# A change to a kernel

A Trainium2 kernel in raw Bass. Each change is traced through the code before it is run; then its result is given, and at the end why.

## The inputs

From the reference program:

~~~python
kernel_name = 'mk_audio_tower_d1_tok_audfeat512_r4_549df8'
~~~

The reference program's inputs, by name, type and shape:

~~~text
x: float32 [32, 1024, 48]
L0_tok_chan_w: float32 [64, 8]
L0_tok_chan_b: float32 [64, 8]
L0_tok_conv_w: float32 [128, 512, 8]
L0_tok_marker: float32 [128]
L0_attn_qkv_w: float32 [384, 128]
L0_attn_qkv_b: float32 [384]
L0_attn_out_w: float32 [128, 128]
L0_attn_out_b: float32 [128]
L0_ffn_Wg: float32 [128, 8]
L0_ffn_bg: float32 [8]
L0_ffn_W1: float32 [8, 128, 128]
L0_ffn_b1: float32 [8, 128]
L0_ffn_W2: float32 [8, 128, 128]
L0_ffn_b2: float32 [8, 128]
~~~

## The kernel

This version passes the check below. Parts that the changes do not touch are left out, as marked.

~~~python
from contextlib import ExitStack
import numpy as np
import concourse.bass as bass
from concourse import mybir
ALU = mybir.AluOpType
ACT = mybir.ActivationFunctionType
F32 = mybir.dt.float32
F32R = mybir.dt.float32r
AX = mybir.AxisListType
P = 128
BATCH, T_RAW, CHANS = 32, 1024, 48
PATCH, PER_CHAN, MAX_CHANS = 8, 8, 64
TOKENS = T_RAW // PATCH
HID = 128
HEADS, HD = 8, 16
EXPERTS = 8
KCH = PATCH * CHANS // P
GB = 4
GROUPS = BATCH // GB
GT = GB * TOKENS
TILES = BATCH + 1
MT = BATCH
EPS = 1e-5
SCALE = HD ** -0.5
XSLOTS = 4
COLS = {}
def _columns():
    at = 0
    for name, n in (("wg", EXPERTS), ("pe", HID), ("cos", TOKENS), ("sin", TOKENS), ("ident", P), ("headmask", HEADS),
# ... lines 30 to 33 left out
        COLS[name] = (at, n)
        at += n
    return at
NCOLS = _columns()
def audio_tower_kernel(nc, xt, convw, consts, wqkv, wo, w1, w2, b2bd, out):
    parts_dram = nc.dram_tensor("parts_dram", [GROUPS, 2, HEADS, 2, HD, GT], F32).ap()
    km_dram = nc.dram_tensor("km_dram", [HEADS, HD], F32).ap()
    ctx = ExitStack()
    with ctx:
        def sb(name, shape, dt=F32):
            return ctx.enter_context(nc.sbuf_tensor(name, shape, dt))
# ... lines 45 to 47 left out
        def const(name):
            at, n = COLS[name]
            return cst[:, at:at + n]
# ... lines 51 to 53 left out
        ones = sb("ones", [P, P])
        pe_bias = sb("pe_bias", [P, HID])
        x_sb = sb("x_sb", [P, XSLOTS, KCH, GT])
        h = sb("h", [P, TILES, HID])
        stats = sb("stats", [P, TILES, 6])
        ln_tmp = sb("ln_tmp", [P, 6, TILES])
        rstd = sb("rstd", [P, TILES])
# ... lines 61 to 67 stand in the diff
        rope_a = sb("rope_a", [P, 2, GB, TOKENS])
        rope_b = sb("rope_b", [P, 2, GB, TOKENS])
        q32 = sb("q32", [P, GB, TOKENS])
        k_all = sb("k_all", [P, BATCH, TOKENS])
# ... lines 72 to 80 stand in the diff
        negm = [sb(f"negm{s}", [P, P], F32R) for s in range(2)]
        probs = sb("probs", [P, 2, HEADS, TOKENS])
        pmk = sb("pmk", [P, 2, TOKENS])
        pmk_hid = sb("pmk_hid", [P, 2, TOKENS], F32R)
        pmk_parts = sb("pmk_parts", [P, 2, TOKENS], F32R)
        attT = sb("attT", [P, 2, GB, 2, TOKENS])
# ... lines 87 to 90 left out
        km_rows = sb("km_rows", [P, HEADS // 2])
        km_hid = sb("km_hid", [P, HEADS // 2], F32R)
        km_parts = sb("km_parts", [P, HEADS // 2], F32R)
        km_stack = sb("km_stack", [P, HEADS // 2, P], F32R)
        qm_shift = sb("qm_shift", [P, 2 * 120 + HEADS])
        vm_heads, bv_wide = cbw[:, 0, :], cbw[:, 1, :]
        qm_tiled = cbw[:, 2, :].rearrange("p (a h) -> p a h", h=HEADS)
        vm_row = sb("vm_row", [1, HID])
        vm_hid = sb("vm_hid", [P, HID], F32R)
        vm_parts = sb("vm_parts", [P, HID], F32R)
        one_parts = sb("one_parts", [P, HID], F32R)
        mq = sb("mq", [P, 2, 4])
        attT_m = sb("attT_m", [P, BATCH])
        conv_flat = conv_sb[:, :, :, :].rearrange("p a b c -> p (a b c)")
# ... lines 105 to 111 stand in the diff
        pmm = x_flat[0:1, 7 * P:9 * P].rearrange("p (a n) -> p a n", a=2)
        pmqT = x_flat[:, 3 * P:5 * P].rearrange("p (a n) -> p a n", a=2)
        mq_sel = x_flat[:, 5 * P:5 * P + BATCH * HEADS].rearrange("p (b h) -> p b h", b=BATCH)
        TE = TILES * EXPERTS
        at = TILES * P
        logits = x_flat[:, at:at + TE].rearrange("p (n e) -> p n e", n=TILES)
        gate = x_flat[:, at + TE:at + 2 * TE].rearrange("p (n e) -> p n e", n=TILES)
        gt = x_flat[:, at + 2 * TE:at + 6 * TE].rearrange("p (a n e) -> p a n e", a=4, n=TILES)
        gs = x_flat[:, at + 6 * TE:at + 7 * TE].rearrange("p (a n) -> p a n", a=8)
        hid = probs[:, :, :, :].rearrange("p a b c -> p a (b c)")[:, :, 0:GT]
        wgrp = pe_bias[:, 0:2 * GB * EXPERTS].rearrange("p (s n) -> p s n", s=2)
        wgrpT = sb("wgrpT", [P, P])
        banks = ctx.enter_context(nc.psum_tensor("banks", [P, 8, 512], F32))
        def bank(n, k=1):
            return banks[:, n:n + k, :].rearrange("p a b -> p (a b)")
# ... lines 127 to 130 left out
        x_in = [sem(f"x_in{s}") for s in range(XSLOTS)]
# ... lines 132 to 155 left out
        ready = {k: sem(f"{k}_ready") for k in ("xnT", "q", "qp", "k", "kp", "v", "smk", "out")}
        taken = {k: sem(f"{k}_taken") for k in ("xnT", "q", "qp", "k", "kp", "v", "smk", "out")}
# ... lines 158 to 160 left out
        ident_r_done = sem("ident_r_done")
# ... lines 162 to 165 left out
        rec_done = sem("rec_done")
# ... lines 167 to 174 left out
        pv_done = sem("pv_done")
        norm_done = sem("norm_done")
# ... lines 177 to 212 left out
        def _(sp):
            sp.dma_start(cst[:, :], consts).then_inc(consts_in, 16)
            sp.dma_start(conv_sb[:, :, :, :], convw).then_inc(conv_in, 16)
            for g in range(XSLOTS):
                sp.dma_start(x_sb[:, g, :, :], xt[g]).then_inc(x_in[g], 16)
            sp.dma_start(wqkv_sb[:, :, :], wqkv).then_inc(weights_in, 16)
            sp.dma_start(wo_sb[:, :], wo).then_inc(weights_in, 16)
            for g in range(XSLOTS, GROUPS):
                sp.wait_ge(tok_done, g - XSLOTS + 1)
                sp.dma_start(x_sb[:, g - XSLOTS, :, :], xt[g]).then_inc(x_in[g - XSLOTS], 16)
# ... lines 223 to 227 left out
            def put(which, g):
                for part in range(2):
                    dst = parts_dram[bass.ds(g, 1), which].rearrange("g h a d n -> g a h d n")[0, part]
                    sp.dma_start(dst, split[:, 2 * which + part, :].bitcast(F32)).then_inc(parts_out[which], 16)
# ... lines 232 to 276 left out
            def ahead(g, s):
# ... lines 278 to 284 left out
            def store(g):
                sp.wait_ge(y_taken, (g + 1) * EXPERTS)
                sp.dma_start(out[bass.ds(g * GB, GB), 1:TOKENS + 1, :].rearrange("b t c -> t b c"),
# ... lines 288 to 294 left out
        def _(pool):
            def hold(signal, value):
                pool.wait_ge(signal, value)
                if not isinstance(value, int):
                    pool.sem_inc(pool_held, 1)
            for s in range(2):
                pool.memset(q_stack[s][:, :, :, :].bitcast(F32), 0.0).then_inc(pool_memsets, 1)
            def stage_a(g, s, first):
                hold(xn_done, g + 1)
                if first:
                    pool.wait_ge(marker_set, 1)
                pool.tensor_tensor(h[:, bass.ds(g * GB, GB), :], h[:, bass.ds(g * GB, GB), :],
                                   obias[:, :].rearrange("p (a n) -> p a n", a=1).to_broadcast([P, GB, HID]),
                                   ALU.add).then_inc(h_biased, 1)
                for which, halves in ((0, ("q", "qp")), (1, ("k", "kp"))):
# ... lines 310 to 313 left out
                    hold(taken[halves[0]], g + 1)
                    hold(taken[halves[1]], g + 1)
                    if which == 0 and (not isinstance(g, int) or g >= 1):
                        hold(ready["smk"], g)
# ... lines 318 to 320 left out
                    if not isinstance(g, int) or g >= 1:
# ... lines 322 to 325 left out
                if not isinstance(g, int) or g >= 1:
                    keep_v(g - 1, 1 - s)
            def keep_v(g, s):
                hold(taken["v"], g + 1)
                pool.tensor_copy(v_all[:, bass.ds(g * GB, GB), :], v_fix[:, s]).then_inc(v_kept, 1)
# ... lines 331 to 336 left out
            def keep(g, s):
                hold(x2t_taken, g + 1)
                pool.tensor_copy(x2T[:, bass.ds(g * GT, GT)], xnT[:, s, :]).then_inc(x2_kept, 1)
# ... lines 340 to 343 left out
            pool.tensor_copy(x2T[:, GROUPS * GT:], xnT[:, 0, 0:P]).then_inc(x2_kept, 1)
            pool.wait_ge(gate_done, 1)
            def regroup(g, s):
                if not isinstance(g, int):
# ... lines 348 to 350 left out
            regroup(0, 0)
            regroup(1, 1)
            with pool.Fori(2, GROUPS - 1, 2) as g:
                regroup(g, 0)
                regroup(g + 1, 1)
# ... lines 356 to 363 stand in the diff
            root(1)
            def take_xnT(g, s):
                act.wait_ge(ready["xnT"], g + 1)
                nc.scalar.copy(xnT[:, s, :], bank(6)).then_inc(taken["xnT"], 1)
            def take_v(g, s):
                act.wait_ge(ready["v"], g + 1)
                if not isinstance(g, int) or g >= 2:
                    act.wait_ge(v_kept, g - 1)
                nc.scalar.copy(v_fix[:, s], bank(7).rearrange("p (b n) -> p b n", b=GB)).then_inc(taken["v"], 1)
            def take_smk(g):
                act.wait_ge(ready["smk"], g + 1)
                nc.scalar.copy(smk_sb[:, bass.ds(g * GB, GB), :], bank(7).rearrange("p (b n) -> p b n", b=GB)[:, :, 0:HEADS]
                               ).then_inc(taken["smk"], 1)
            def exps(n, b, late):
                act.wait_ge(scored, n + 1)
                if late:
# ... lines 380 to 386 stand in the diff
                                     scale=SCALE).then_inc(exp_done, 1)
            def step(g, s):
                static = isinstance(g, int)
                for b in range(GB):
# ... lines 391 to 403 stand in the diff
            for half in range(2):
                act.wait_ge(mq_max, half + 1)
                nc.scalar.activation(pmq[:, half, :], bank(6 + half)[:, 0:P + 1], ACT.Exp,
                                     bias=mq[:, half, 1:2], scale=SCALE,
                                     accum_out=mq[:, half, 2:3]).then_inc(mq_exp, 1)
            root(2)
            def take_x2(g, s):
                act.wait_ge(x2t_ready, g + 1)
                if not isinstance(g, int) or g >= 2:
                    act.wait_ge(x2_kept, g - 1)
                    act.wait_ge(logits_ready, g - 1)
                nc.scalar.copy(xnT[:, s, :], bank(s)).then_inc(x2t_taken, 1)
# ... lines 416 to 423 left out
            nc.scalar.copy(xnT[:, 0, 0:P], bank(0)[:, 0:P]).then_inc(x2t_taken, 1)
            act.wait_ge(gap_done, 1)
            nc.scalar.activation(gs[:, 3, :], gs[:, 2, :], ACT.Exp).then_inc(gap_exp, 1)
            def gelu(n, e, cols, late):
                act.wait_ge(hid_ready, n + 1)
                if late:
                    act.wait_ge(y_ready, n - 1)
                at, _ = COLS["b1"]
                nc.scalar.activation(hid[:, e % 2, 0:cols], bank(e % 2)[:, 0:cols], ACT.Gelu,
                                     bias=cst[:, at + e:at + e + 1]).then_inc(gelu_done, 1)
            def experts(g, first=False):
                for e in range(EXPERTS):
                    gelu(g * EXPERTS + e, e, GT, not first or e >= 2)
                    if e == 1:
                        act.wait_ge(wT_ready, g + 1)
                        if not first:
                            act.wait_ge(b2_ready, g)
                        nc.scalar.copy(wgrpT[0:GB * EXPERTS, :],
# ... lines 442 to 445 left out
            for e in range(EXPERTS):
                gelu(GROUPS * EXPERTS + e, e, BATCH, True)
                if e == 1:
                    act.wait_ge(wT_ready, GROUPS + 1)
                    act.wait_ge(b2_ready, GROUPS)
                    nc.scalar.copy(wgrpT[0:EXPERTS, 0:BATCH],
                                   bank(5)[0:EXPERTS, 0:BATCH]).then_inc(wT_taken, 1)
        @block.vector
        def _(dve):
            v = nc.vector
            links = [0]
            def link(ins):
                links[0] += 1
                ins.then_inc(dve_chain, 1)
                dve.wait_ge(dve_chain, links[0])
            v.memset(ones[:, :], 1.0).then_inc(h_done, 1)
            v.memset(km_pad[:, :], 0.0).then_inc(taken["out"], 1)
            v.memset(qm_shift[:, :], 0.0).then_inc(h_done, 1)
            v.memset(wgrpT[:, :], 0.0)
# ... lines 465 to 472 stand in the diff
            dve.wait_ge(conv_in, 16)
            for table, acc in (("cb", cbw), ("cw", weff)):
                at, _ = COLS[table]
                for d in range(PER_CHAN):
                    for j in range(KCH):
                        c = at + j * PER_CHAN + d
# ... lines 479 to 481 left out
                        else:
                            ins = v.scalar_tensor_tensor(out=acc[:, j, :], in0=conv_sb[:, j, d, :], scalar=w,
                                                         in1=acc[:, j, :], op0=ALU.mult, op1=ALU.add)
                    if d < PER_CHAN - 1:
                        link(ins)
                ins.then_inc(weff_done, 1)
            dve.wait_ge(bias_sum, 1)
            v.tensor_tensor(pe_bias[:, :], bank(2)[:, 0:HID], const("pe"), ALU.add).then_inc(pe_bias_done, 1)
            dve.wait_ge(pe_bias_done, 1)
            at, _ = COLS["marker"]
            link(v.tensor_copy(h[0:BATCH, MT, :], cst[0:BATCH, at:at + HID]))
            link(v.bn_stats(stats[:, MT, :], h[:, MT, :]))
            def grp(t, g):
                return t[:, bass.ds(g * GB, GB), :]
            def tok(g, s):
                dve.wait_ge(tok_done, g + 1)
                v.tensor_tensor(grp(h, g), bank(s).rearrange("p (b n) -> p b n", b=GB),
                                pe_bias[:, :].rearrange("p (a n) -> p a n", a=1).to_broadcast([P, GB, HID]),
# ... lines 500 to 509 left out
            def layernorm_scales():
# ... lines 511 to 514 left out
                link(v.tensor_tensor(t[2], se, so, ALU.add))
                link(v.tensor_tensor(t[3], t[1], t[1], ALU.mult))
                link(v.scalar_tensor_tensor(out=t[1], in0=t[3], scalar=float(HID) / 4, in1=t[2],
# ... lines 518 to 521 left out
                link(v.reciprocal(rstd[:, :], t[5]))
                link(v.scalar_tensor_tensor(out=shift[:, :], in0=t[0], scalar=-0.5, in1=rstd[:, :],
# ... lines 524 to 533 left out
            v.tensor_scalar(bv_wide[:, :], ones[:, :], cst[:, bias_at + 4:bias_at + 5], None,
# ... lines 535 to 540 left out
            v.tensor_scalar(km_pad[:, :].rearrange("p (a n) -> p a n", a=4)[:, :, 0:HEADS],
                            const("headmask").rearrange("p (a h) -> p a h", a=1).to_broadcast([P, 4, HEADS]),
                            qm[:, 1:2], None, ALU.mult)
            v.tensor_scalar(qm_shift[:, 120:120 + HEADS], const("headmask"), qm[:, 0:1], None, ALU.mult)
            v.tensor_scalar(qm_tiled[:, :, :],
                            const("headmask").rearrange("p (a h) -> p a h", a=1).to_broadcast([P, 16, HEADS]),
                            qm[:, 0:1], None, ALU.mult)
            v.tensor_copy(vm_row[:, :], bank(3)[0:1, 128:256])
            at, _ = COLS["low_key"]
            low_key = cst[:, at:at + 1]
            link(v.tensor_tensor(vm_heads[:, :], bank(3)[:, 128:256], const("headrows"), ALU.mult))
            v.scalar_tensor_tensor(out=one_parts[:, :], in0=const("headrows"), scalar=low_key,
                                   in1=const("headrows"), op0=ALU.mult, op1=ALU.subtract)
            link(v.tensor_scalar(vm_hid[:, :], vm_heads[:, :], low_key, None, ALU.mult))
            v.tensor_tensor(vm_parts[:, :], vm_hid[:, :], vm_heads[:, :], ALU.subtract)
            at, _ = COLS["parity"]
            for e in range(2):
                v.tensor_scalar(wo_head[:, e, :], wo_sb[:, :], cst[:, at + e:at + e + 1], None, ALU.mult)
            v.tensor_tensor(obias[:, :], bank(3)[:, 256:384], const("ob"), ALU.add).then_inc(marker_set, 1)
            dve.wait_ge(marker_set, 1)
            v.tensor_tensor(h[0:BATCH, MT, :], h[0:BATCH, MT, :], obias[0:BATCH, :], ALU.add)
            def make_xn(g, s):
                if not isinstance(g, int) or g >= 2:
                    dve.wait_ge(ready["xnT"], g - 1)
                for b in range(GB):
                    ins = normalize(xn[:, s, b, :], g * GB + b)
                ins.then_inc(xn_done, 1)
            def take(name, g):
                c = ("q", "qp", "k", "kp").index(name)
                bank_of = {"q": 7, "qp": 6, "k": 7, "kp": 6}[name]
                table = const("cos" if c % 2 == 0 else "sin")
                dst = (rope_a if c % 2 == 0 else rope_b)[:, c // 2]
                dve.wait_ge(ready[name], g + 1)
                if not isinstance(g, int) or g >= 1:
                    dve.wait_ge(rope_summed, 2 * g - 1 + c // 2)
                v.scalar_tensor_tensor(out=dst, in0=bank(bank_of).rearrange("p (b t) -> p b t", b=GB),
                                       scalar=cst[:, bias_at + c:bias_at + c + 1],
                                       in1=table.rearrange("p (a t) -> p a t", a=1).to_broadcast([P, GB, TOKENS]),
                                       op0=ALU.add, op1=ALU.mult).then_inc(taken[name], 1)
            def negmax_of(n, b, s, smk_ready, late):
                dve.wait_ge(max_scored, n + 1)
                v.tensor_reduce(negmax[:, b % 2, :], bank(0, 2).rearrange("p (h t) -> p h t", h=HEADS),
                                AX.X, ALU.max, negate=True).then_inc(row_max, 1)
                dve.wait_ge(row_max, n + 1)
                if smk_ready is not None:
                    dve.wait_ge(taken["smk"], smk_ready)
                if late:
                    dve.wait_ge(scored, n - 1)
                wide = [t.rearrange("p (a h) -> p a h", a=1).to_broadcast([P, 4, HEADS])
                        for t in (smk_sb[:, bass.ds(n, 1), :].rearrange("p a h -> p (a h)"),
                                  negmax[:, b % 2, :])]
                v.scalar_tensor_tensor(out=negm[b % 2][:, :].rearrange("p (a n) -> p a n", a=4)[:, :, 0:HEADS],
                                       in0=wide[0], scalar=-1.0, in1=wide[1], op0=ALU.mult, op1=ALU.min
                                       ).then_inc(negm_done, 1)
            def split_pmk(n, b):
                dve.wait_ge(exp_done, n + 1)
                v.tensor_tensor(pmk_parts[:, b % 2, :], pmk_hid[:, b % 2, :], pmk[:, b % 2, :], ALU.subtract
                                ).then_inc(pmk_split, 1)
# ... lines 599 to 607 stand in the diff
                dve.wait_ge(h_biased, g + 1)
                v.tensor_tensor(grp(h, g), bank(6).rearrange("p (b n) -> p b n", b=GB), grp(h, g),
                                ALU.add).then_inc(taken["out"], 1)
                dve.wait_ge(taken["out"], g + 2)
                for b in range(GB):
                    ins = v.bn_stats(stats[:, bass.ds(g * GB + b, 1), :].rearrange("p a n -> p (a n)"),
                                     h[:, bass.ds(g * GB + b, 1), :].rearrange("p a n -> p (a n)"))
                ins.then_inc(stats_done, 1)
            def stack_km():
                dve.wait_ge(km_in, 8 * 16)
                low, _ = COLS["low_row"]
                at, _ = COLS["row_parity"]
                link(v.tensor_scalar(km_hid[:, :], km_rows[:, :], cst[:, low:low + 1], None, ALU.mult))
                link(v.tensor_tensor(km_parts[:, :], km_rows[:, :], km_hid[:, :], ALU.subtract))
                for r in range(HEADS // 2):
                    ins = v.tensor_scalar(
                        km_stack[:, r, :].rearrange("p (a n) -> p a n", a=4)[:, :, 2 * r:2 * r + 2],
                        cst[:, at:at + 2].rearrange("p (a e) -> p a e", a=1).to_broadcast([P, 4, 2]),
                        km_parts[:, r:r + 1].bitcast(F32), None, ALU.mult)
                ins.then_inc(km_stacked, 1)
            make_xn(0, 0)
            make_xn(1, 1)
            for name in ("q", "qp", "k", "kp"):
                take(name, 0)
            make_xn(2, 0)
            for name in ("q", "qp", "k", "kp"):
                take(name, 1)
            stack_km()
            negmax_of(0, 0, 0, 1, False)
            negmax_of(1, 1, 0, None, False)
            def dve_step(g, s):
                static = isinstance(g, int)
                first = static and g == 0
# ... lines 641 to 672 stand in the diff
            for half in range(2):
                dve.wait_ge(mq_step, half + 1)
                link(v.tensor_reduce(mq[:, half, 0:1], bank(6 + half)[:, 0:P + 1], AX.X, ALU.max))
                v.tensor_scalar(mq[:, half, 1:2], mq[:, half, 0:1], -SCALE, None,
                                ALU.mult).then_inc(mq_max, 1)
            for half in range(2):
                dve.wait_ge(mq_exp, half + 1)
                link(v.reciprocal(mq[:, half, 3:4], mq[:, half, 2:3]))
# ... lines 681 to 687 left out
            link(v.tensor_tensor(mq_sel[:, :, :],
                                 bank(6)[:, 0:BATCH * HEADS].rearrange("p (b h) -> p b h", b=BATCH),
                                 const("headmask").rearrange("p (a h) -> p a h", a=1)
                                 .to_broadcast([P, BATCH, HEADS]), ALU.mult))
            v.tensor_reduce(attT_m[:, :], mq_sel[:, :, :], AX.X, ALU.add).then_inc(mq_att, 1)
            dve.wait_ge(mq_step, 5)
            link(v.tensor_tensor(h[0:BATCH, MT, :], bank(7)[0:BATCH, 0:HID], h[0:BATCH, MT, :], ALU.add))
            link(v.bn_stats(stats[:, MT, :], h[:, MT, :]))
            dve.wait_ge(stats_done, 2 * GROUPS)
            layernorm_scales()
            def x2(g, s):
                if not isinstance(g, int) or g >= 2:
# ... lines 700 to 703 left out
            def take_logits(g, s, n=GB):
                dve.wait_ge(logits_ready, g + 1)
                at, _ = COLS["bg"]
                v.tensor_tensor(logits[:, bass.ds(g * GB, n), :],
                                bank(2 + s)[:, 0:n * P].rearrange("p (b e) -> p b e", b=n)[:, :, 0:EXPERTS],
                                const("bg").rearrange("p (a e) -> p a e", a=1).to_broadcast([P, n, EXPERTS]),
# ... lines 710 to 723 left out
            def wide(t):
                return t.rearrange("p (n a) -> p n a", a=1).to_broadcast([P, TILES, EXPERTS])
            rank = const("rank").rearrange("p (a e) -> p a e", a=1).to_broadcast([P, TILES, EXPERTS])
            def best(scores, top, pick, tmp):
                link(v.tensor_reduce(top, scores, AX.X, ALU.max))
                link(v.tensor_tensor(tmp, scores, wide(top), ALU.is_equal))
                link(v.tensor_tensor(tmp, tmp, rank, ALU.mult))
                link(v.tensor_reduce(gs[:, 7, :], tmp, AX.X, ALU.max))
                link(v.tensor_tensor(pick, tmp, wide(gs[:, 7, :]), ALU.is_equal))
            best(logits[:, :, :], gs[:, 0, :], gt[:, 0], gt[:, 2])
            link(v.scalar_tensor_tensor(out=gt[:, 3], in0=gt[:, 0], scalar=-3.0e38, in1=logits[:, :, :],
# ... lines 735 to 738 left out
            link(v.tensor_scalar(gs[:, 4, :], gs[:, 3, :], 1.0, None, ALU.add))
            link(v.reciprocal(gs[:, 5, :], gs[:, 4, :]))
            link(v.tensor_tensor(gs[:, 6, :], gs[:, 5, :], gs[:, 3, :], ALU.mult))
            v.tensor_tensor(gt[:, 2], gt[:, 0], wide(gs[:, 5, :]), ALU.mult)
            link(v.tensor_tensor(gt[:, 3], gt[:, 1], wide(gs[:, 6, :]), ALU.mult))
            v.tensor_tensor(gate[:, :, :], gt[:, 2], gt[:, 3], ALU.add).then_inc(gate_done, 1)
            dve.wait_ge(gate_done, 1)
            def add_y(m, e, g, tiles, rows):
                dve.wait_ge(y_ready, m + 1)
                for b in range(tiles):
                    t = h[0:rows, bass.ds(g * GB + b, 1), :].rearrange("p a n -> p (a n)")
                    w = gate[0:rows, bass.ds(g * GB + b, 1), e]
                    ins = v.scalar_tensor_tensor(out=t, in0=bank(2 + e % 2)[0:rows, b * P:b * P + P],
# ... lines 752 to 767 left out
        def _(pe):
            mm = nc.tensor.matmul
# ... lines 770 to 772 left out
            for j in range(KCH):
                ins = mm(bank(2)[:, 0:HID], ones[:, :], cbw[:, j, :], start=(j == 0), stop=(j == KCH - 1))
            ins.then_inc(bias_sum, 1)
            pe.wait_ge(weff_done, 2)
            def tok(g, slot, landed):
                pe.wait_ge(x_in[slot], landed)
                pe.wait_ge(h_done, g + 1)
                for b in range(GB):
                    for j in range(KCH):
                        ins = mm(bank(slot % 2)[:, b * P:(b + 1) * P], x_sb[:, slot, j, b * P:(b + 1) * P],
                                 weff[:, j, :], start=(j == 0), stop=(j == KCH - 1))
                ins.then_inc(tok_done, 1)
            with pe.Fori(0, GROUPS - XSLOTS + 1, XSLOTS) as g:
                for slot in range(XSLOTS):
                    tok(g + slot, slot, g * (16 // XSLOTS) + 16)
            ident = const("ident")
            pe.wait_ge(setup_xn, 1)
            nc.tensor.transpose(bank(3)[:, 0:P], xn[:, 1, 0, :], ident).then_inc(setup_ready, 1)
            pe.wait_ge(setup_taken, 2)
            pe.wait_ge(weights_in, 32)
            mm(bank(3)[:, 0:1], wqkv_sb[:, 0, :], xnT_m[:, 0:1], start=True, stop=True)
            mm(bank(3)[:, 1:2], wqkv_sb[:, 2, :], xnT_m[:, 0:1], start=True, stop=True)
            mm(bank(3)[:, 128:256], xnT_m[:, 0:1].to_broadcast([P, P]), wqkv_sb[:, 4, :], start=True, stop=True)
            mm(bank(3)[:, 256:384], bv_wide[:, :], wo_sb[:, :], start=True, stop=True).then_inc(setup_ready, 1)
            def transposes(g, s):
                pe.wait_ge(xn_done, g + 1)
                if not isinstance(g, int) or g >= 1:
                    pe.wait_ge(taken["kp"], g)
                if not isinstance(g, int) or g >= 3:
                    pe.wait_ge(taken["out"], g - 2)
# ... lines 803 to 827 stand in the diff
                             start=True, stop=True)
                ins.then_inc(ready["smk"], 1)
            def project_out(g, s, last=False):
                pe.wait_ge(norm_done, (g + 1) * GB)
                if not last:
                    pe.wait_ge(taken["kp"], g + 4)
                else:
                    pe.wait_ge(taken["out"], g + 1)
                for b in range(GB):
                    for e in range(2):
                        ins = mm(bank(6)[:, b * P:(b + 1) * P], attT[:, s, b, e, :], wo_head[:, e, :],
                                 start=(e == 0), stop=(e == 1))
                ins.then_inc(ready["out"], 1)
            def score_max(n, b, s, landed):
                if landed is not None:
                    pe.wait_ge(q_stacked[s], landed[0])
# ... lines 844 to 892 stand in the diff
                    return 16 * NQ * (g // 2 + 1), 16 * NK * (g // 2 + 1)
                return (g - s) * (8 * NQ) + 16 * NQ, (g - s) * (8 * NK) + 16 * NK
            pe.wait_ge(ident_r_done, 1)
            pe.wait_ge(marker_set, 1)
            for g in range(2):
# ... lines 898 to 908 stand in the diff
            def step(g, s):
                static = isinstance(g, int)
                first = static and g == 0
# ... lines 912 to 946 stand in the diff
            pe.wait_ge(taken["out"], GROUPS + 1)
            for half in range(2):
                for b in range(16):
                    mm(bank(6 + half)[:, 0:P], qm_shift[:, 120 - HEADS * b:248 - HEADS * b],
                       k_all[:, 16 * half + b, :], start=(b == 0), stop=(b == 15))
                mm(bank(6 + half)[:, P:P + 1], qm_tiled[:, :, :].rearrange("p a h -> p (a h)"), qm[:, 1:2],
                   start=True, stop=True).then_inc(mq_step, 1)
            pe.wait_ge(norm_done, BATCH)
            for half in range(2):
                pe.wait_ge(mq_norm, half + 1)
                nc.tensor.transpose(bank(4)[:, half * P:(half + 1) * P], pmq[:, half, 0:P], ident)
                ins = mm(bank(5)[0:1, half * P:(half + 1) * P], pmq[:, half, P:P + 1], ident,
# ... lines 959 to 962 left out
            mm(bank(6)[:, 0:BATCH * HEADS], vm_row[:, :], pmm[:, :, :].rearrange("p a n -> p (a n)"),
               start=True, stop=False, skip_group_check=True)
            for b in range(BATCH):
                ins = mm(bank(6)[:, b * HEADS:(b + 1) * HEADS], v_all[:, b, :],
                         pmqT[:, :, :].rearrange("p a n -> p (a n)")[:, b * HEADS:(b + 1) * HEADS],
                         start=False, stop=(b == BATCH - 1), skip_group_check=True)
            ins.then_inc(mq_step, 1)
            pe.wait_ge(mq_att, 1)
            mm(bank(7)[0:BATCH, 0:HID], attT_m[:, :], wo_sb[:, :], start=True, stop=True).then_inc(mq_step, 1)
            def x2(g, s):
                pe.wait_ge(x2n_done, g + 1)
                if not isinstance(g, int) or g >= 2:
                    pe.wait_ge(x2t_taken, g - 1)
                for b in range(GB):
                    ins = nc.tensor.transpose(bank(s)[:, b * P:(b + 1) * P], xn[:, s, b, :], ident)
                ins.then_inc(x2t_ready, 1)
            wg_at, _ = COLS["wg"]
            def gate_logits(g, s, tiles=GB):
                pe.wait_ge(x2t_taken, g + 1)
                if not isinstance(g, int) or g >= 1:
                    pe.wait_ge(logits_taken, g)
                for b in range(tiles):
                    ins = mm(bank(2 + s)[:, b * P:(b + 1) * P], xnT[:, s, b * P:(b + 1) * P],
# ... lines 986 to 997 left out
            nc.tensor.transpose(bank(0)[:, 0:P], xn[:, 0, 0, :], ident).then_inc(x2t_ready, 1)
# ... lines 999 to 1003 left out
            def hidden(n, e, g, cols, late):
                if late:
                    pe.wait_ge(gelu_done, n - 1)
                mm(bank(e % 2)[:, 0:cols], w1_sb[:, e, :], x2T[:, bass.ds(g * GT, cols)], start=True,
                   stop=True).then_inc(hid_ready, 1)
            def expert_out(n, e, tiles, rows, late):
                pe.wait_ge(gelu_done, n + 1)
                if late:
                    pe.wait_ge(y_taken, n - 1)
                for b in range(tiles):
                    ins = mm(bank(2 + e % 2)[0:rows, b * P:(b + 1) * P], hid[:, e % 2, b * P:b * P + rows],
                             w2_sb[:, e, :], start=True, stop=True)
                ins.then_inc(y_ready, 1)
            def gates_up(g, s, tiles, rows, late):
# ... lines 1018 to 1022 left out
                idn = ident if tiles == GB else cst[0:BATCH, COLS["ident"][0]:COLS["ident"][0] + BATCH]
                mm(bank(5)[0:tiles * EXPERTS, 0:rows], src, idn, start=True, stop=True).then_inc(wT_ready, 1)
# ... lines 1025 to 1110 left out
~~~

## The check

Each version is built for the chip and then run in the instruction-level simulator with its race detector on. The run must end, and the outputs must be finite and agree with the reference within bounds. A version can fail by a data race, a semaphore race, a deadlock, NaN or inf, wrong values, a read of memory that it has not written, or a refusal by the build. The simulator fills memory that was never written with NaN and refuses most reads of bytes that still belong to an earlier tile.

## Change 1, to the kernel above

~~~diff
--- before.py
+++ after.py
@@ -61,7 +61,8 @@
         shift = sb("shift", [P, TILES])
         wqkv_sb = sb("wqkv_sb", [P, 5, HID])
         wo_sb = sb("wo_sb", [P, HID])
-        ident_r = sb("ident_r", [P, 3, P], F32R)
+        ident_r = sb("ident_r", [P, P], F32R)
+        ones_head = sb("ones_head", [P, 2, 32])
         xn = sb("xn", [P, 2, GB, HID])
         xnT = sb("xnT", [P, 2, GT])
         xnT_m = sb("xnT_m", [P, 1])
@@ -72,9 +73,7 @@
         v_all = sb("v_all", [P, BATCH, HID])
         split = sb("split", [P, 4, GT], F32R)
         q_stack = [sb(f"q_stack{s}", [P, HEADS, GB, TOKENS], F32R) for s in range(2)]
-        KB = HEADS // 2 * GB
-        k_zeros = [sb(f"k_stack{s}", [P, KB + 2, TOKENS], F32R) for s in range(2)]
-        k_stack = [t[:, 1:KB + 1, :].rearrange("p (r b) t -> p r b t", b=GB) for t in k_zeros]
+        k_stack = [sb(f"k_stack{s}", [P, HEADS // 2, GB, TOKENS], F32R) for s in range(2)]
         v_fix = sb("v_fix", [P, 2, GB, HID])
         smk_sb = sb("smk_sb", [P, BATCH, HEADS])
         negmax = sb("negmax", [P, 2, HEADS])
@@ -105,7 +104,7 @@
         w1_sb = conv_flat[:, 0:EXPERTS * HID].rearrange("p (e n) -> p e n", e=EXPERTS)
         w2_sb = conv_flat[:, EXPERTS * HID:2 * EXPERTS * HID].rearrange("p (e n) -> p e n", e=EXPERTS)
         b2_sb = conv_flat[:, 2 * EXPERTS * HID:(2 * EXPERTS + GB) * HID].rearrange("p (b n) -> p b n", b=GB)
-        rec = x_sb[:, XSLOTS - 1, 0, :].rearrange("p (s n) -> p s n", s=2)
+        rec = x_sb[:, XSLOTS - 1, 0, 0:2 * TOKENS].rearrange("p (s n) -> p s n", s=2)
         x_flat = x_sb[:, :, :, :].rearrange("p a b c -> p (a b c)")
         x2T = x_flat[:, 0:TILES * P]
         pmq = x_flat[:, 0:2 * (P + 1)].rearrange("p (a n) -> p a n", a=2)
@@ -356,8 +355,7 @@
         @block.scalar
         def _(act):
             act.wait_ge(consts_in, 16)
-            act.wait_ge(memsets_done, 1)
-            nc.scalar.copy(ident_r[:, 1, :], const("ident")).then_inc(ident_r_done, 1)
+            nc.scalar.copy(ident_r[:, :], const("ident")).then_inc(ident_r_done, 1)
             def root(n):
                 act.wait_ge(var_done, n)
                 nc.scalar.activation(ln_tmp[:, 5, :], ln_tmp[:, 4, :], ACT.Sqrt).then_inc(std_done, 1)
@@ -380,7 +378,7 @@
                     act.wait_ge(pv_done, n - 1)
                 nc.scalar.activation(probs[:, b % 2].rearrange("p h t -> p (h t)"), bank(2, 2),
                                      ACT.Exp, scale=SCALE)
-                mk = bank(4 + b % 2)[:, 256:384]
+                mk = bank(4 + b % 2)[:, 384:512]
                 nc.scalar.activation(pmk[:, b % 2, :], mk, ACT.Exp, scale=SCALE)
                 at, _ = COLS["hide_high"]
                 nc.scalar.activation(pmk_hid[:, b % 2, :], mk, ACT.Exp, bias=cst[:, at:at + 1],
@@ -391,13 +389,13 @@
                     exps(g * GB + b, b, not static or g * GB + b >= 2)
                     if b == 0 and not (static and g + 2 >= GROUPS):
                         take_xnT(g + 2, s)
-                    if b == 1 and not (static and g + 1 >= GROUPS):
+                    if b == 0 and not (static and g + 1 >= GROUPS):
                         take_v(g + 1, 1 - s)
-                    if b == 2 and not (static and g + 2 >= GROUPS):
+                    if b == 3 and not (static and g + 2 >= GROUPS):
                         take_smk(g + 2)
             take_xnT(0, 0)
+            take_smk(0)
             take_v(0, 0)
-            take_smk(0)
             take_xnT(1, 1)
             take_smk(1)
             groups(act, step)
@@ -465,8 +463,9 @@
             v.memset(km_stack[:, :, :].bitcast(F32), 0.0)
             for s in range(2):
                 v.memset(negm[s][:, :].bitcast(F32), 0.0)
-                v.memset(k_zeros[s][:, 0:KB + 2:KB + 1, :].bitcast(F32), 0.0)
-            v.memset(ident_r[:, 0:3:2, :].bitcast(F32), 0.0)
+            link(v.memset(ones_head[:, :, :], 0.0))
+            for e in range(2):
+                v.memset(ones_head[:, e, HD * e:HD * e + HD], 1.0)
             v.memset(h[:, MT, :], 0.0).then_inc(memsets_done, 1)
             dve.wait_ge(memsets_done, 1)
             dve.wait_ge(consts_in, 16)
@@ -599,9 +598,10 @@
             def norm(n, b, s):
                 dve.wait_ge(pv_done, n + 1)
                 od = bank(4 + b % 2)
-                v.reciprocal(rec[:, b % 2, :], od[:, 256:512]).then_inc(rec_done, 1)
+                v.reciprocal(rec[:, b % 2, :], od[:, 256:384]).then_inc(rec_done, 1)
                 dve.wait_ge(rec_done, n + 1)
-                v.tensor_tensor(attT[:, s, b].rearrange("p e t -> p (e t)"), od[:, 0:256], rec[:, b % 2, :],
+                v.tensor_tensor(attT[:, s, b], od[:, 0:256].rearrange("p (e t) -> p e t", e=2),
+                                rec[:, b % 2:b % 2 + 1, :].to_broadcast([P, 2, TOKENS]),
                                 ALU.mult).then_inc(norm_done, 1)
             def take_out(g):
                 dve.wait_ge(ready["out"], g + 1)
@@ -641,32 +641,31 @@
                 ahead = not (static and g + 2 >= GROUPS)
                 last = static and g == GROUPS - 1
                 n = g * GB
+                if not first:
+                    norm(n - 1, GB - 1, 1 - s)
+                split_pmk(n, 0)
                 negmax_of(n + 2, 2, s, None, True)
-                split_pmk(n, 0)
+                if not (static and g + 3 >= GROUPS):
+                    make_xn(g + 3, 1 - s)
+                norm(n, 0, s)
+                split_pmk(n + 1, 1)
+                negmax_of(n + 3, 3, s, None, True)
                 if ahead:
                     take("q", g + 2)
-                if not first:
-                    norm(n - 1, GB - 1, 1 - s)
-                if ahead:
                     take("qp", g + 2)
-                    take("k", g + 2)
-                negmax_of(n + 3, 3, s, None, True)
-                split_pmk(n + 1, 1)
-                if ahead:
-                    take("kp", g + 2)
-                norm(n, 0, s)
+                norm(n + 1, 1, s)
+                split_pmk(n + 2, 2)
                 if not last:
                     negmax_of(n + 4, 0, 1 - s, g + 2, True)
-                split_pmk(n + 2, 2)
+                if ahead:
+                    take("k", g + 2)
+                    take("kp", g + 2)
+                norm(n + 2, 2, s)
+                split_pmk(n + 3, 3)
+                if not last:
+                    negmax_of(n + 5, 1, 1 - s, None, True)
                 if not first:
                     take_out(g - 1)
-                norm(n + 1, 1, s)
-                if not last:
-                    negmax_of(n + 5, 1, 1 - s, None, True)
-                split_pmk(n + 3, 3)
-                norm(n + 2, 2, s)
-                if not (static and g + 3 >= GROUPS):
-                    make_xn(g + 3, 1 - s)
             groups(dve, dve_step)
             norm(BATCH - 1, 3, 1)
             take_out(GROUPS - 1)
@@ -803,25 +802,24 @@
                 for b in range(GB):
                     ins = nc.tensor.transpose(bank(6)[:, b * P:(b + 1) * P], xn[:, s, b, :], ident)
                 ins.then_inc(ready["xnT"], 1)
-            AFTER = {"q": "smk", "qp": "xnT", "k": "q", "kp": "qp"}
             def project(name, g, s):
-                if name != "q":
-                    pe.wait_ge(taken[AFTER[name]], g + 1)
-                else:
+                if name in ("q", "qp"):
                     pe.wait_ge(taken["xnT"], g + 1)
-                    if not isinstance(g, int) or g >= 1:
-                        pe.wait_ge(taken["smk"], g)
+                if name == "q" and (not isinstance(g, int) or g >= 1):
+                    pe.wait_ge(taken["v"], g)
+                if name in ("k", "kp"):
+                    pe.wait_ge(taken[{"k": "q", "kp": "qp"}[name]], g + 1)
                 c = ("q", "qp", "k", "kp").index(name)
                 mm(bank(7 if c % 2 == 0 else 6), wqkv_sb[:, c, :], xnT[:, s, :], start=True,
                    stop=True).then_inc(ready[name], 1)
-            def project_v(g, s, before, count):
-                pe.wait_ge(taken[before], count)
+            def project_v(g, s):
+                pe.wait_ge(taken["smk"], g + 1)
                 for b in range(GB):
                     ins = mm(bank(7)[:, b * P:(b + 1) * P], xnT[:, s, b * P:(b + 1) * P], wqkv_sb[:, 4, :],
                              start=True, stop=True)
                 ins.then_inc(ready["v"], 1)
-            def marker_scores(g, before, count):
-                pe.wait_ge(taken[before], count)
+            def marker_scores(g):
+                pe.wait_ge(taken["k"], g + 1)
                 pe.wait_ge(q_split, g + 1)
                 for b in range(GB):
                     ins = mm(bank(7)[:, b * P:(b + 1) * P], q32[:, b, :], km_pad[:, :],
@@ -844,49 +842,46 @@
                     pe.wait_ge(k_stacked[s], landed[1])
                 if not (isinstance(n, int) and n == 0):
                     pe.wait_ge(negm_done, n)
-                for r in range(HEADS // 2):
-                    k = 1 + r * GB + b
-                    for e in range(2):
-                        pair = k_zeros[s][:, k:KB + 2:KB + 1 - k, :] if e == 0 else k_zeros[s][:, 0:k + 1:k, :]
-                        ins = mm(bank(r // 2)[:, r % 2 * 2 * P:(r % 2 + 1) * 2 * P].rearrange(
-                            "p (e t) -> p e t", e=2), q_stack[s][:, 2 * r + e, b, :], pair,
-                            start=(e == 0), stop=(e == 1))
+                for hd in range(HEADS):
+                    ins = mm(bank(hd // 4)[:, hd % 4 * P:(hd % 4 + 1) * P], q_stack[s][:, hd, b, :],
+                             k_stack[s][:, hd // 2, b, :], start=True, stop=True)
                 ins.then_inc(max_scored, 1)
-            idents = [ident_r[:, 1 - e:3 - e, :].rearrange("p a n -> p (a n)") for e in range(2)]
-            def score(n, b, s, late):
+            def score(n, b, s):
                 pe.wait_ge(negm_done, n + 1)
                 if not (isinstance(n, int) and n == 0):
                     pe.wait_ge(exp_done, n)
-                if late:
-                    pe.wait_ge(norm_done, n - 1)
                 nm = negm[b % 2]
                 for r in range(HEADS // 2):
                     at = r % 2 * 2 * P
                     mm(bank(2 + r // 2)[:, at:at + 2 * P], k_stack[s][:, r, b, :],
                        q_stack[s][:, 2 * r:2 * r + 2, b, :], start=True, stop=False)
                     for e in range(2):
-                        mm(bank(2 + r // 2)[:, at:at + 2 * P],
-                           nm[:, 2 * r + e:2 * r + e + 1].to_broadcast([P, P]), idents[e],
+                        mm(bank(2 + r // 2)[:, at + e * P:at + (e + 1) * P],
+                           nm[:, 2 * r + e:2 * r + e + 1].to_broadcast([P, P]), ident_r[:, :],
                            start=False, stop=(e == 1))
-                mk = bank(4 + b % 2)
-                mm(mk[:, 256:512], nm[:, :], idents[0], start=True, stop=True)
+                if not isinstance(n, int) or n >= 2:
+                    pe.wait_ge(norm_done, n - 1)
+                mk = bank(4 + b % 2)[:, 384:512]
+                mm(mk, nm[:, :], ident_r[:, :], start=True, stop=False)
                 for hd in range(HEADS):
-                    ins = mm(mk[:, 256:384], km_stack[:, hd // 2, :], q_stack[s][:, hd, b, :], start=False,
-                             stop=True, skip_group_check=True)
+                    ins = mm(mk, km_stack[:, hd // 2, :], q_stack[s][:, hd, b, :], start=False,
+                             stop=(hd == HEADS - 1))
                 ins.then_inc(scored, 1)
             def weigh(n, b, s):
                 pe.wait_ge(exp_done, n + 1)
                 pe.wait_ge(pmk_split, n + 1)
                 od = bank(4 + b % 2)
-                for part in range(2):
-                    col = slice(part * 2 * P, (part + 1) * 2 * P)
-                    mm(od[:, col].rearrange("p (e t) -> p e t", e=2), (vm_parts, one_parts)[part][:, :],
-                       pmk_parts[:, b % 2:b % 2 + 1, :].to_broadcast([P, 2, TOKENS]), start=True, stop=False)
+                mm(od[:, 0:256].rearrange("p (e t) -> p e t", e=2), vm_parts[:, :],
+                   pmk_parts[:, b % 2:b % 2 + 1, :].to_broadcast([P, 2, TOKENS]), start=True, stop=False)
+                for r in range(HEADS // 2):
+                    mm(od[32 * r:32 * r + 32, 0:256], v_fix[:, s, b, 32 * r:32 * r + 32],
+                       probs[:, b % 2, 2 * r:2 * r + 2, :].rearrange("p e t -> p (e t)"),
+                       start=False, stop=True)
+                mm(od[:, 256:384], one_parts[:, :], pmk_parts[:, b % 2, :], start=True, stop=False)
+                for e in range(2):
                     for r in range(HEADS // 2):
-                        w = v_fix[:, s, b, 32 * r:32 * r + 32] if part == 0 else ones[:, 0:32]
-                        ins = mm(od[32 * r:32 * r + 32, col], w,
-                                 probs[:, b % 2, 2 * r:2 * r + 2, :].rearrange("p e t -> p (e t)"),
-                                 start=False, stop=True)
+                        ins = mm(od[32 * r:32 * r + 32, 256:384], ones_head[:, e, :],
+                                 probs[:, b % 2, 2 * r + e, :], start=False, stop=(e == 1))
                 ins.then_inc(pv_done, 1)
             def landed(g, s):
                 if isinstance(g, int):
@@ -898,11 +893,9 @@
                 transposes(g, g)
                 for name in ("q", "qp", "k", "kp"):
                     project(name, g, g)
+                marker_scores(g)
                 if g == 0:
-                    project_v(0, 0, "k", 1)
-                    marker_scores(0, "v", 1)
-                else:
-                    marker_scores(1, "k", 2)
+                    project_v(0, 0)
             score_max(0, 0, 0, landed(0, 0))
             score_max(1, 1, 0, None)
             pe.wait_ge(km_stacked, 1)
@@ -912,35 +905,35 @@
                 ahead = not (static and g + 2 >= GROUPS)
                 last = static and g == GROUPS - 1
                 n = g * GB
-                score(n, 0, s, not first)
+                score(n, 0, s)
+                if not first:
+                    weigh(n - 1, GB - 1, 1 - s)
                 score_max(n + 2, 2, s, None)
                 if ahead:
                     transposes(g + 2, s)
-                if not first:
-                    weigh(n - 1, GB - 1, 1 - s)
+                if not last:
+                    project_v(g + 1, 1 - s)
+                score(n + 1, 1, s)
+                weigh(n, 0, s)
+                score_max(n + 3, 3, s, None)
                 if ahead:
                     project("q", g + 2, s)
                     project("qp", g + 2, s)
-                score(n + 1, 1, s, not first)
-                score_max(n + 3, 3, s, None)
+                score(n + 2, 2, s)
+                weigh(n + 1, 1, s)
+                if not last:
+                    score_max(n + 4, 0, 1 - s, landed(g + 1, 1 - s))
                 if ahead:
                     project("k", g + 2, s)
                     project("kp", g + 2, s)
-                weigh(n, 0, s)
+                score(n + 3, 3, s)
+                weigh(n + 2, 2, s)
                 if not last:
-                    project_v(g + 1, 1 - s, *(("k", g + 3) if ahead else ("smk", GROUPS)))
-                score(n + 2, 2, s, True)
-                if not last:
-                    score_max(n + 4, 0, 1 - s, landed(g + 1, 1 - s))
+                    score_max(n + 5, 1, 1 - s, None)
                 if not first:
                     project_out(g - 1, 1 - s, not ahead)
-                weigh(n + 1, 1, s)
                 if ahead:
-                    marker_scores(g + 2, "v", g + 2)
-                score(n + 3, 3, s, True)
-                if not last:
-                    score_max(n + 5, 1, 1 - s, None)
-                weigh(n + 2, 2, s)
+                    marker_scores(g + 2)
             groups(pe, step)
             weigh(BATCH - 1, 3, 1)
             project_out(GROUPS - 1, 1, True)
~~~

### Trace

1. The hunks in order.
   - `ident_r` shrinks to [P, P]; `ones_head` [P, 2, 32] is new.
   - `k_zeros` becomes `k_stack`, without the zero slots.
   - `rec` becomes 2 x 128 columns of `x_sb`.
   - ACT drops the `memsets_done` wait, and `mk` moves to columns 384:512.
   - `take_v` moves to b == 0, `take_smk` to b == 3, and the prologue order becomes smk, v.
   - DVE memsets `ones_head`; `norm` reads a 128-column denominator and broadcasts `rec`.
   - `dve_step` is reordered.
   - PE: `project`, `project_v`, `marker_scores`, `score_max`, `score`, `weigh`, the prologue and `step` all change.

2. `ones_head` writers: `link(v.memset(ones_head..., 0.0))` waits on `dve_chain`, then two memsets write 1.0, then `v.memset(h[:, MT, :]...).then_inc(memsets_done, 1)`. PE reads `ones_head` in `weigh`, long after `pe.wait_ge(marker_set, 1)`. DVE completes in order, so later DVE increments cover the two memsets. Does the early link upset counts? `links[0]` counts itself, and `then_inc` on `dve_chain` is 1 each. Closed.

3. `ident_r` is written by ACT alone, after `consts_in`; PE waits `ident_r_done`. The removed zero planes have no reader left, as `idents` is gone. The `memsets_done` wait guarded only the planes beside it. The `k_stack` writers are DMAs in unprinted lines using `k_stack[s]`; the new tensor has the same [P, 4, GB, TOKENS] form. All the rows they fill must be complete, as before, since the old real slots were not memset either.

4. Bank 4+b%2 layout. `score` writes mk at 384:512, `weigh` writes 0:256 and 256:384. Order on PE: score(n), weigh(n-1), score_max(n+2), and so on. score(n) goes to bank 4+n%2, last used by weigh(n-2), read by norm(n-2). Before mk: `pe.wait_ge(norm_done, n - 1)` for n>=2; norm(n-2) makes the count n-1. Good. mk's start=True clears the whole bank's bits, and weigh(n-2) is done by then. Then weigh(n) has start=True at 0:256, clearing bits; the mk group is closed and exp has read it, by `exp_done >= n+1`. The later start=True at 256:384 clears bits again, after the output group at 0:256 finished. Its r matmuls accumulate at 0:256 first; the `ones_head` ones follow at 256:384. Every group is closed before the next start.

5. Do the quadrant matmuls add correctly? `vm_parts` start=True covers 128 partitions x 256 columns, sets the bits, and each r adds on its own quadrant. Denominator: `one_parts` @ `pmk_parts`, then for e and r `ones_head[:, e, :]` gives ones in columns 16e:16e+16, so partitions 32r+16e.. receive the sum of probs for head 2r+e, zero elsewhere. The denominator partition d of head hd then holds head hd's sum over 128 queries. Numerator: od[:, 0:256] holds, for e, v columns 32r.. against probs of head 2r+e; the halves with the wrong head parity are numerically useless and `wo_head[:, e]` zeroes them by parity. Previously the denominator was per (e, t) for all 32 rows; now partition p has its own head's sum. Useless rows are divided by the other head's sum: finite, times zero. Does `one_parts` give the marker term per head? headrows x (low_key - 1), the same weight as before, with rows selected by the partition's head; for the output partition, the marker of its own head. The old e broadcast of the same `pmk_parts` gave the same term to both e halves, including the right one. Numerically right.

6. Could the useless rows overflow? Scores are shifted by the per-head max, so the sum for any head is at least about 1 when its max includes the marker: `negm` = min(-smk, negmax). Finite.

7. `score`: the bias matmul now writes 128 columns at `at + e*P`, start=False after start=True on 256 columns. The first e's `stop` is False and the second's True, over different columns. The first half's group is then never stopped by its own matmul: the opener covered at:at+256 with stop=False; e=0 covers at:at+128 with stop=(e == 1) = False; e=1 covers at+128:at+256 with stop True. Does a check complain when ACT reads columns whose last matmul had stop False? The Trainium skill's PSUM page says `last_mm` behaves as 0x0, so the chip does not care. As for the simulator, `weigh` in the passing code opened 128 partitions and stopped in quadrants with stop=True each; each piece there got a stop. Here columns 0:128 of each pair never do. In the passing file `vm_row` (start=True, stop=False) is followed by pieces with stop only at the last b under `skip_group_check=True`, and DVE reads all of them. In `score` no flag stands. The new `weigh` denominator is different: e=0 stop False, e=1 stop True on the same quadrant, which is whole.

8. What would a group check track? If it is by zero region (bank x quadrant), the stop at the second half closes the group for that region. In the passing `weigh`, four matmuls with stop=True in four quadrants closed one opener, each its own region; that suits a per-region rule. The passing `mk` code wrote `idents[0]` with start=True, stop=True, then start=False, `skip_group_check=True`, since the group was already closed. The `vm_row` case would be legal under a per-region rule, yet carries the flag; that leaves the question open.

9. PE waits for banks 6/7. Step g=0: transposes(2) write bank 6 after `taken["kp"]` >= 2. project_v(1) writes bank 7 after `taken["smk"]` >= 2; prologue marker_scores(1) made it, ACT takes it. project q(2) waits xnT>=3 and v>=2; k waits q; marker_scores(2) waits k>=3 and `q_split` >= 3. Prologue g=1: project q(1) waits v>=1, i.e. project_v(0), which waits smk>=1, from ACT take_smk(0) before take_v(0). Good. transposes(g+2) with bank 6 and out: the printed wait is `taken["out"] >= g-2` for its g argument G. At step g, G=g+2 waits taken out >= g. The memset makes 1, take_out(g-2) makes g. The order out(g-2) at the end of step g-1 is before transposes at step g, so the wait must cover take_out(g-2) = count g. Covered.

10. project_out(g-1) waits `norm_done >= 4g` and `taken["kp"] >= g+3`: kp(g+2) gives g+3. Good. In the last steps, `taken["out"] >= g` covers take_out(g-2). At g=6, ahead is False, so bank 6 held kp(7) earlier, taken before. `xnT` slot reuse: project_v(g+1) reads slot 1-s, and take_xnT(g+3) in the next step waits transposes(g+3), issued after it on PE in order. Same slot, closed. ACT at b=0 of step g: take_xnT(g+2), slot s, last read by project_v(g) at step g-1, before. Good.

11. `v_fix` slot reuse: take_v(g+1) writes slot 1-s, last read by weigh(n-1) of group g-1. It was formerly at b == 1. Now PE issues weigh(n-1) before project_v(g+1), so `ready["v"]` covers it. Pool's keep_v(g-1) is covered by `v_kept >= g`: G=g+1, wait g, which is keep_v(g-1). Pool stage_a(g+1) runs keep_v(g). Its stage waits are `xn_done`, `taken["q"]` and so on. stage_a(g+1) is the last of its order: keep_v(g-1) sits in stage_a(g), which needs taken q,k(g), `ready["smk"]` and h, among others, and keep_v(g-1) itself waits `taken["v"]` >= g. Closed.

12. Deadlock cycle. ACT step g: exps b0, take_xnT, take_v, exps b1, b2, b3, take_smk(g+2). PE needs xnT for q after score n+1; ACT gives it. PE's marker_scores(g+2) ends the step; ACT takes after exp(n+3), scored earlier. DVE negmax_of(n+4) waits `taken["smk"]` >= g+2: smk(g+1), taken at the end of step g-1. Good. DVE first norm(n-1) waits weigh(n-1), which needs exp and split; split_pmk(n-1) was in the prior step. PE score(n) waits negm(n) and exp(n-1), fine. negmax(n+2) waits score_max(n+2), after weigh(n-1); its `scored >= n+1` is score(n). DVE make_xn(g+3) waits `ready["xnT"]` >= g+2, transposes(g+1), done. norm(n,0) needs weigh(n), after score(n+1), needing negm(n+1), done; project_v(g+1) waits ACT's smk. Then split(n+1), negmax(n+3), takes. score(n+2) needs norm(n), done; weigh(n+1) needs split(n+1), done; norm(n+1) follows. score_max(n+4) waits landed stacks for g+1, whose DMAs depend on take(g+1) a step earlier. take k needs project k, which waits q taken. score(n+3) waits negm(n+3) and norm(n+1). No cycle. `q_split` for g+2 needs Pool stage_a(g+2), which waits `taken` qp(g+2) and `ready["smk"]` >= g+2, already made. It also waits `xn_done`, made earlier. take_out(g-1) waits `h_biased >= g`. No cycle.

13. Races in score_max banks 0,1: `negm_done >= n` before score_max(n) covers row_max(n-1). score banks 2,3 are guarded by exp. `probs` reuse: exp(n) waits pv n-1. `pmk_parts` reuse: split(n) overwrites the slot read by weigh(n-2); DVE runs norm(n-1) or norm(n-2), which waited pv, before it. `pmk_hid` by ACT is guarded likewise. `rec` slot reuse is same-engine with waits. `attT` slot s: norm(n,0) of group g overwrites slot s used by project_out(g-2), taken by take_out(g-2) in step g-1, on DVE before. Closed.

14. `negm` is rewritten by negmax(n+2) after `scored >= n+1`. `q_stack`/`k_stack` refill by Pool/DMA rests on left-out waits; the printed order of score and score_max against scored counts is unchanged at group ends: score(n+3) is still last. A refill for g+2 must wait scored of group g, which does not depend on order. xn slot: make_xn(g+3) into 1-s waits transposes(g+1) ready. Pool's wait on `xn_done >= g+1` before adding obias to h: normalize reads h(g) first. Closed.

15. Weighing: the arithmetic, waits and PSUM groups hold. The riskiest access is the score bias pair, whose first half has no stop of its own; a zero-region group is closed by the second, and the bits are unaffected. Next riskiest is mk at 384:512 beside the old output, closed by `norm_done >= n-1`. The forecast is a pass, with doubt kept for the group check and for left-out refill waits.

Verdict before the run: it passes the check (chance of passing: 76 in 100).

### Result

The version passed the check.

## Why change 1 passed

A near version failed with a data race:

~~~text
PsumBankConflict: PSUM bank conflict (core 0): PE WRITE(banks) and the earlier DVE READ(banks) both use PSUM bank 4, partitions 0-31, and nothing orders them: the earlier instruction is DVE instruction #168 and engine PE is only synchronized with DVE instructions through #163.
Prior Instruction I-1287 : DVE Reciprocal wait:S[pv_done]>=1 out=[dt.float32@x_sb_set+4608:[[6144, 128], [1, 128]]] in=[dt.float32@banks_set+2304:[[4096, 128], [1, 128]]]  update:S[rec_done]++1
[cut]
~~~

From that version to this one (the hunks that bear on the fault; 5 others are left out):

~~~diff
--- before.py
+++ after.py
@@ -862,4 +860,6 @@
                            nm[:, 2 * r + e:2 * r + e + 1].to_broadcast([P, P]), ident_r[:, :],
                            start=False, stop=(e == 1))
+                if not isinstance(n, int) or n >= 2:
+                    pe.wait_ge(norm_done, n - 1)
                 mk = bank(4 + b % 2)[:, 384:512]
                 mm(mk, nm[:, :], ident_r[:, :], start=True, stop=False)
@@ -871,6 +871,4 @@
                 pe.wait_ge(exp_done, n + 1)
                 pe.wait_ge(pmk_split, n + 1)
-                if not isinstance(n, int) or n >= 2:
-                    pe.wait_ge(norm_done, n - 1)
                 od = bank(4 + b % 2)
                 mm(od[:, 0:256].rearrange("p (e t) -> p e t", e=2), vm_parts[:, :],
~~~

The likeliest break is the marker-score write, `mk = bank(4 + b % 2)[:, 384:512]`, into a bank that `norm` of two tiles earlier still reads. The line that keeps it right is `pe.wait_ge(norm_done, n - 1)`, set in `score` just before the first `mk` matmul. For n = 2 it demands `norm_done` >= 1, which norm(0) gives after both its reads.

The near version had that wait only in `weigh`, after `score` had written. Its message shows a DVE Reciprocal with `wait:S[pv_done]>=1`, so norm(0), reading at 2304 = 4 x 512 + 256: bank 4, columns 256 to 383. The PE writer is not named; likely it is score(2)'s first `mk` matmul. PE knew DVE only through #163, and the read is #168. Its `negm_done` >= 3 comes from negmax_of(2), which DVE issues before norm(0) in this version too, and `exp_done` >= 2 is an ACT count. Neither covers norm(0).

Disjoint columns do not help: the PSUM page's rule, matching the message, is by bank and 32-partition quadrant. The kernel before the change was protected by `if late:` with the same wait at the top of `score`.

The trace in hindsight. The forecast was right. Step 4 decided it, with the correct count: norm(n-2) brings `norm_done` to n-1.

Step 5 is false in "head hd's sum over 128 queries". `k_stack` is the stationary operand in `score`, so the partitions of `probs` are keys; the matmul sums over 128 keys, for each query column. Its conclusion stands.

The doubt in steps 7 and 8 about the half-pair whose last matmul has stop False is settled for the build and simulator. On the chip, the PSUM page gives `last_mm` no observable effect. Step 14's stack refills, step 11's Pool order and the `q_split` part of step 12 rested partly on left-out lines; the pass agrees, without showing those lines.

To carry over. When a PSUM result moves into a bank whose other columns another engine still reads, check that the wait for that reader stands before the first write to the bank, not merely before a later one.
